# A change to a kernel

A Trainium2 kernel in Tile for eight cores. Each change is traced through the code before it is run; then its result is given, and at the end why.

## The inputs

From the reference program:

~~~python
kernel_name = 'mk_hybrid_d1_jaxref_r4_0cc6c8'
~~~

The reference program's inputs, by name, type and shape, before any split over the cores:

~~~text
L0_attn_a_hidden_states: bfloat16 [4, 1024, 512]
L0_attn_a_Wq: bfloat16 [512, 512]
L0_attn_a_Wk: bfloat16 [512, 512]
L0_attn_a_Wv: bfloat16 [512, 512]
L0_attn_a_Wo: bfloat16 [512, 512]
L0_attn_a_gamma: bfloat16 [32]
L0_attn_a_beta: bfloat16 [32]
L0_attn_b_Wqkv_w: bfloat16 [576, 512]
L0_attn_b_Wqkv_b: bfloat16 [576]
L0_attn_b_out_w: bfloat16 [512, 512]
L0_attn_b_out_b: bfloat16 [512]
L0_ffn_W_gate: bfloat16 [16, 512]
L0_ffn_W_qkv: bfloat16 [1536, 512]
~~~

## The kernel

This version passes the check below.

~~~python
import math
import concourse.bass as bass
import concourse.tile as tile
from concourse import mybir
from concourse.kernels.custom_comms.operand import DstId, remote_transfer
from concourse.libnrt import PhysicalAddress, get_dma_mask_from_physical, logical_to_physical_core_id
BF = mybir.dt.bfloat16
F32 = mybir.dt.float32
U32 = mybir.dt.uint32
ALU = mybir.AluOpType
ACTF = mybir.ActivationFunctionType
POOL = mybir.EngineType.Pool
SP = mybir.EngineType.SP
B, T, C, H, D = 4, 1024, 512, 16, 32
NJ = 4
NT = 8
NEG = -1.0e30
SQ = 4
SCALE = 1.0 / math.sqrt(D)
def input_shard_spec():
    return {}
def _popcount(m):
    return bin(m).count("1")
def kernel(tc: tile.TileContext, ins: dict, outs: list) -> None:
    nc = tc.nc
    out = outs[0]
    hs = ins["L0_attn_a_hidden_states"].rearrange("b t c -> (b t) c")
    wq_d, wk_d, wv_d, wo_d = (ins["L0_attn_a_" + n] for n in ("Wq", "Wk", "Wv", "Wo"))
    gamma_d, beta_d = ins["L0_attn_a_gamma"], ins["L0_attn_a_beta"]
    wbqkv_d, bbqkv_d = ins["L0_attn_b_Wqkv_w"], ins["L0_attn_b_Wqkv_b"]
    wbo_d, bbo_d = ins["L0_attn_b_out_w"], ins["L0_attn_b_out_b"]
    wg_d, wf_d = ins["L0_ffn_W_gate"], ins["L0_ffn_W_qkv"]
    ctxs = []
    def pool(**kw):
        cm = tc.tile_pool(**kw)
        p = cm.__enter__()
        ctxs.append(cm)
        return p
    const = pool(name="const", bufs=1)
    big = pool(name="big", bufs=1)
    work = pool(name="work", bufs=2)
    small = pool(name="small", bufs=4)
    pp = pool(name="pp", bufs=5)
    ps_s = pool(name="ps_s", bufs=2, space=bass.MemoryType.PSUM)
    ps_o = pool(name="ps_o", bufs=2, space=bass.MemoryType.PSUM)
    ps_w = pool(name="ps_w", bufs=2, space=bass.MemoryType.PSUM)
    def own_base(eng):
        pid = eng.partition_id()
        return eng.snap((pid // 2) * T + pid % 2)
    sp_own = own_base(nc.sync)
    def rows(i0, n):
        return hs[bass.ds(sp_own + 2 * i0, n, step=2), :]
    def t4(name):
        return big.tile([128, 4, C], BF, name=name, tag="t4", bufs=7)
    def ld_w(eng, dst, src):
        eng.dma_start(out=dst[:], in_=src.rearrange("(o p) c -> p o c", p=128))
    xres = [big.tile([128, C], BF, name="xres%d" % j) for j in range(NJ)]
    wk, wv, wq = t4("wk"), t4("wv"), t4("wq")
    grow = const.tile([1, 3, 4, D], BF, name="grow")
    def ld_row4(eng, i, src):
        eng.dma_start(out=grow[:, i, :, :], in_=src.rearrange("(o d) -> o d", o=1).unsqueeze(1).broadcast_to([1, 4, D]))
    ld_w(nc.scalar, wk, wk_d)
    nc.sync.dma_start(out=xres[0][:], in_=rows(0, 128))
    ld_row4(nc.scalar, 0, gamma_d)
    ld_row4(nc.scalar, 1, beta_d)
    ld_w(nc.scalar, wv, wv_d)
    nc.sync.dma_start(out=xres[1][:], in_=rows(128, 128))
    ld_w(nc.sync, wq, wq_d)
    nc.sync.dma_start(out=xres[2][:], in_=rows(256, 128))
    nc.sync.dma_start(out=xres[3][:], in_=rows(384, 128))
    wo = t4("wo")
    ld_w(nc.sync, wo, wo_d)
    wf = [t4("wf%d" % i) for i in range(3)]
    for i in range(3):
        ld_w(nc.sync, wf[i], wf_d[512 * i:512 * (i + 1), :])
    wg = big.tile([16, C], BF, name="wg")
    nc.sync.dma_start(out=wg[:], in_=wg_d[:, :])
    wb, wbo = t4("wb"), t4("wbo")
    wbkv = big.tile([64, C], BF, name="wbkv")
    bqrow = const.tile([1, C], BF, name="bqrow")
    bvrow = const.tile([1, D], BF, name="bvrow")
    borow = const.tile([1, C], BF, name="borow")
    nc.sync.dma_start(out=wbkv[:], in_=wbqkv_d[512:576, :])
    ld_row4(nc.sync, 2, bbqkv_d[512:544])
    nc.sync.dma_start(out=bqrow[:], in_=bbqkv_d[0:512].rearrange("(o d) -> o d", o=1))
    nc.sync.dma_start(out=bvrow[:], in_=bbqkv_d[544:576].rearrange("(o d) -> o d", o=1))
    nc.sync.dma_start(out=borow[:], in_=bbo_d.rearrange("(o d) -> o d", o=1))
    ld_w(nc.sync, wb, wbqkv_d[0:512, :])
    ld_w(nc.sync, wbo, wbo_d)
    ident = const.tile([128, 128], BF, name="ident")
    nc.gpsimd.memset(ident[:], 0.0)
    nc.gpsimd.affine_select(out=ident[:], in_=ident[:], compare_op=ALU.not_equal, fill=1.0,
                            base=0, pattern=[[-1, 128]], channel_multiplier=1)
    qbd = [big.tile([128, 4, 4, 128], BF, name="qbd%d" % i) for i in range(5)]
    ones_row = const.tile([1, 128], BF, name="ones_row")
    nc.vector.memset(ones_row[:], 1.0)
    mhalf = const.tile([128, 8], F32, name="mhalf")
    nc.gpsimd.memset(mhalf[:], -0.5)
    cen = const.tile([128, 128], BF, name="cen")
    cng = const.tile([128, 128], BF, name="cng")
    blk = const.tile([128, 4], BF, name="blk")
    nc.vector.memset(blk[:], 0.0)
    for g in range(4):
        nc.vector.memset(blk[32 * g:32 * g + 32, g:g + 1], 1.0 / 32)
    nc.vector.tensor_scalar(out=cen[:].rearrange("p (g d) -> p g d", g=4),
                            in0=blk[:].unsqueeze(2).broadcast_to([128, 4, 32]),
                            scalar1=-1.0, scalar2=None, op0=ALU.mult)
    nc.vector.tensor_tensor(out=cen[:], in0=cen[:], in1=ident[:], op=ALU.add)
    for i in range(5):
        nc.vector.memset(qbd[i][:], 0.0)
    def column(dst, i):
        ps = ps_w.tile([128, 1], F32, name="ps_col", tag="w")
        nc.tensor.matmul(ps[:], lhsT=grow[:, i, :, :].rearrange("o r d -> o (r d)"), rhs=ones_row[:, 0:1],
                         start=True, stop=True)
        nc.vector.tensor_copy(out=dst[:], in_=ps[:])
    gcolf = const.tile([128, 1], F32, name="gcolf")
    bcol = const.tile([128, 1], BF, name="bcol")
    bcolT = const.tile([128, 1], F32, name="bcolT")
    column(gcolf, 0)
    column(bcol, 1)
    nc.vector.tensor_scalar(out=cng[:], in0=cen[:], scalar1=gcolf[:, 0:1], scalar2=None, op0=ALU.mult)
    ps = ps_w.tile([128, 1], F32, name="ps_b", tag="w")
    nc.tensor.matmul(ps[:], lhsT=cen[:], rhs=bcol[:], start=True, stop=True)
    nc.vector.tensor_copy(out=bcolT[:], in_=ps[:])
    def transpose_w(dst, src, evac):
        for o0 in range(0, 4, 2):
            ps = ps_w.tile([128, 4, 2, 128], BF, name="ps_wt", tag="w")
            for o in range(2):
                for c in range(4):
                    nc.tensor.transpose(ps[:, c, o, :], src[:, o0 + o, c * 128:(c + 1) * 128], ident[:])
            evac(dst[:, :, o0 * 128:(o0 + 2) * 128], ps[:].rearrange("p c o k -> p c (o k)"))
            yield
    def act_copy(o, i):
        nc.scalar.copy(out=o, in_=i)
    def dve_copy(o, i):
        nc.vector.tensor_copy(out=o, in_=i)
    def centred_weights(dst, src):
        for o0 in range(0, 4, 2):
            ps = ps_s.tile([128, 2, 4, 128], F32, name="ps_cw", tag="S")
            for o in range(2):
                for c in range(4):
                    nc.tensor.matmul(ps[:, o, c, :], lhsT=src[:, o0 + o, c * 128:(c + 1) * 128], rhs=cng[:],
                                     start=True, stop=True)
            (act_copy, dve_copy)[o0 // 2](
                dst[:, :, o0 * 128:(o0 + 2) * 128].rearrange("p c (o k) -> p o c k", o=2), ps[:])
            yield
    def layer_norm_T(x_ap, xT):
        st = small.tile([128, 2, 6], F32, name="st", tag="st")
        mv = small.tile([128, 2], F32, name="mv", tag="mv")
        rs = small.tile([128, 1], F32, name="rs", tag="rs")
        ve = small.tile([128, 1], F32, name="ve", tag="ve")
        nb = small.tile([128, 1], F32, name="nb", tag="nb")
        for i in range(2):
            nc.vector.bn_stats(out=st[:, i, :], in_=x_ap[:, 256 * i:256 * i + 256])
        nc.vector.bn_aggr(out=mv[:], in_=st[:].rearrange("p a s -> p (a s)"))
        nc.vector.tensor_scalar(out=ve[:], in0=mv[:, 1:2], scalar1=1e-5, scalar2=None, op0=ALU.add)
        nc.gpsimd.tensor_tensor(out=rs[:], in0=ve[:], in1=mhalf[:, 0:1], op=ALU.pow)
        nc.vector.scalar_tensor_tensor(out=nb[:], in0=mv[:, 0:1], scalar=-1.0, in1=rs[:], op0=ALU.mult, op1=ALU.mult)
        yield
        xn = work.tile([128, C], BF, name="xn", tag="xn", bufs=3)
        nc.vector.tensor_scalar(out=xn[:], in0=x_ap, scalar1=rs[:, 0:1], scalar2=nb[:, 0:1], op0=ALU.mult, op1=ALU.add)
        yield
        transpose_x(xT, xn, 0, 4)
        yield
    def transpose_x(dst, src, c0, n):
        ps = ps_w.tile([128, n, 128], BF, name="ps_xt%d" % n, tag="w")
        for c in range(n):
            nc.tensor.transpose(ps[:, c, :], src[:, (c0 + c) * 128:(c0 + c + 1) * 128], ident[:])
        nc.vector.tensor_copy(out=dst[:, c0:c0 + n, :], in_=ps[:])
    def new_xT():
        return work.tile([128, 4, 128], BF, name="xT", tag="xT", bufs=3)
    def spread_q(l, j, qT):
        qb = qbd[(l * NJ + j) % 5]
        for g in range(4):
            (nc.gpsimd if g % 2 else nc.vector).tensor_copy(out=qb[32 * g:32 * g + 32, :, g, :],
                                                            in_=qT[32 * g:32 * g + 32, :, :])
    def proj_T(wT, xT, bias_row=None):
        ps = ps_w.tile([128, 4, 128], F32, name="ps_pj", tag="w")
        for m in range(4):
            for c in range(4):
                nc.tensor.matmul(ps[:, m, :], lhsT=wT[:, c, m * 128:(m + 1) * 128], rhs=xT[:, c, :],
                                 start=(c == 0), stop=(c == 3 and bias_row is None))
            if bias_row is not None:
                nc.tensor.matmul(ps[:, m, :], lhsT=bias_row[:, m * 128:(m + 1) * 128], rhs=ones_row[:],
                                 start=False, stop=True)
        return ps
    kT1 = [big.tile([128, 4, 4, 64], BF, name="kT1_%d" % j) for j in range(NJ)]
    V1 = [big.tile([128, 2, H, 33], BF, name="V1_%d" % j) for j in range(NJ)]
    kvT = [[big.tile([128, 4, 64], BF, name="kvT_%d_%d" % (l, j)) for j in range(NJ)] for l in range(1, 4)]
    Vx = [[big.tile([128, 2, 34], BF, name="Vx_%d_%d" % (l, j)) for j in range(NJ)] for l in range(1, 4)]
    G = [big.tile([128, 8, C], BF, name="G_%d" % j) for j in range(NJ)]
    shared = [kT1[j][:, :, 1:3, :] for j in range(NJ)] + [kvT[l][j][:, 1:3, :] for l in range(3) for j in range(NJ)]
    for v in V1 + [v for vs in Vx for v in vs]:
        vv = v[:].rearrange("p u h d -> p u (h d)") if len(v.shape) == 4 else v[:]
        shared += [vv[64:128, 0, :], vv[0:64, 1, :]]
    shared += [G[j][:, 1:8, :] for j in range(NJ)]
    def send_kv(cc, l, j):
        sem = cc.sems[l * NJ + j]
        n_inc = 0
        if l == 0:
            kk, vv = kT1[j], V1[j][:].rearrange("p u h d -> p u (h d)")
            pairs = [(kk[:, m, b, :], kk[:, m, a, :]) for m in range(4) for b, a in ((1, 0), (2, 3))]
        else:
            kk, vv = kvT[l - 1][j], Vx[l - 1][j][:]
            pairs = [(kk[:, 1, :], kk[:, 0, :]), (kk[:, 2, :], kk[:, 3, :])]
        pairs += [(vv[64:128, 0, :], vv[0:64, 0, :]), (vv[0:64, 1, :], vv[64:128, 1, :])]
        for arm in tc.SwitchCoreId([POOL], n=128):
            pa = arm.pa
            to = PhysicalAddress.from_phys(pa.phys ^ 1, node_id=arm.node_id_4)
            assert to.rid == pa.rid
            mask = get_dma_mask_from_physical(pa.phys, to.phys)
            engines = [e for e in range(16) if mask >> e & 1]
            k = min(len(pairs), len(engines))
            cut = [engines[i % k::k] for i in range(len(pairs))]
            n_inc = sum(len(es) for es in cut)
            cc.remote_dma_fused([
                remote_transfer(dst_ids=[DstId(rid=to.rid, pnc=to.pnc)], dma_engine_mask=sum(1 << e for e in es),
                                remote_sem=sem.sem, src=src, dst=dst) for es, (dst, src) in zip(cut, pairs)])
        acq = [kk[:, :, 1:3, :] if l == 0 else kk[:, 1:3, :], vv[64:128, 0, :], vv[0:64, 1, :]]
        cc.wait_inc(sem, n_inc, acquire=acq)
    wqT, wkT, wvT, woT = (big.tile([128, 4, C], BF, name=n, tag="wT4", bufs=4) for n in ("wqT", "wkT", "wvT", "woT"))
    wfT = big.tile([128, 4, 3 * C], BF, name="wfT")
    wgT = big.tile([128, 4, H], BF, name="wgT")
    wbkT = big.tile([128, 4, 4, D], BF, name="wbkT")
    wbvT = big.tile([128, 4, D], BF, name="wbvT")
    bk1 = const.tile([128, 1], F32, name="bk1")
    late = {}
    def prep_ffn():
        for i in (1, 2, 0):
            yield from transpose_w(wfT[:, :, i * C:(i + 1) * C], wf[i], dve_copy)
        ps = ps_w.tile([128, 4, H], BF, name="ps_g", tag="w")
        for c in range(4):
            nc.tensor.transpose(ps[:, c, :], wg[:, c * 128:(c + 1) * 128], ident[0:16, 0:16])
        nc.vector.tensor_copy(out=wgT[:], in_=ps[:])
        yield
    def prep_b():
        column(bk1, 2)
        late["wbT"] = big.tile([128, 4, C], BF, name="wbT", tag="wT4", bufs=4)
        yield from transpose_w(late["wbT"], wb, dve_copy)
        ps = ps_w.tile([128, 4, 64], BF, name="ps_kvt", tag="w")
        for c in range(4):
            nc.tensor.transpose(ps[:, c, :], wbkv[:, c * 128:(c + 1) * 128], ident[0:64, 0:64])
        kvt = work.tile([128, 4, 64], BF, name="kvt", tag="kg")
        nc.vector.tensor_copy(out=kvt[:], in_=ps[:])
        nc.gpsimd.tensor_copy(out=wbkT[:], in_=kvt[:, :, 0:32].unsqueeze(2).broadcast_to([128, 4, 4, 32]))
        nc.gpsimd.tensor_copy(out=wbvT[:], in_=kvt[:, :, 32:64])
        yield
        late["wboT"] = big.tile([128, 4, C], BF, name="wboT", tag="wT4", bufs=4)
        yield from transpose_w(late["wboT"], wbo, dve_copy)
    epsq = const.tile([128, NJ, H], F32, name="epsq")
    def var_heads(sq):
        ps = ps_w.tile([128, H], F32, name="ps_var", tag="w")
        for m in range(4):
            nc.tensor.matmul(ps[:, 4 * m:4 * m + 4], lhsT=sq[:, m, :], rhs=blk[:], start=True, stop=True)
        return ps
    def pre_a(cc, j):
        xT = new_xT()
        yield from layer_norm_T(xres[j][:], xT)
        ps = proj_T(wkT, xT)
        nc.vector.tensor_scalar(out=kT1[j][:, :, 0:4:3, :], in0=ps[:].rearrange("p m (u k) -> p m u k", u=2),
                                scalar1=bcolT[:, 0:1], scalar2=None, op0=ALU.add)
        sqk = work.tile([128, 4, 128], BF, name="sq", tag="sq")
        nc.scalar.activation(out=sqk[:], in_=ps[:], func=ACTF.Square, bias=bcolT[:, 0:1])
        yield
        ps = var_heads(sqk)
        rk2 = small.tile([128, H], F32, name="rk2", tag="rk2")
        nc.vector.tensor_scalar(out=rk2[:], in0=ps[:], scalar1=1e-5, scalar2=None, op0=ALU.add)
        nc.vector.reciprocal(out=rk2[:], in_=rk2[:])
        yield
        ps = ps_w.tile([128, H, 32], F32, name="ps_v", tag="w")
        for c in range(4):
            nc.tensor.matmul(ps[:].rearrange("p h d -> p (h d)"), lhsT=xT[:, c, :], rhs=wvT[:, c, :],
                             start=(c == 0), stop=(c == 3))
        for u in range(2):
            r = slice(64 * u, 64 * u + 64)
            nc.vector.tensor_tensor(out=V1[j][r, u, :, 0:32], in0=ps[r, :, :],
                                    in1=rk2[r, :].unsqueeze(2).broadcast_to([64, H, 32]), op=ALU.mult)
            nc.gpsimd.tensor_copy(out=V1[j][r, u, :, 32], in_=rk2[r, :])
        yield
        send_kv(cc, 0, j)
        ps = proj_T(wqT, xT)
        qT = work.tile([128, 4, 128], BF, name="qT", tag="qT", bufs=2)
        nc.vector.tensor_scalar(out=qT[:], in0=ps[:], scalar1=bcolT[:, 0:1], scalar2=None, op0=ALU.add)
        sqq = work.tile([128, 4, 128], BF, name="sq", tag="sq")
        nc.scalar.activation(out=sqq[:], in_=ps[:], func=ACTF.Square, bias=bcolT[:, 0:1])
        spread_q(0, j, qT)
        yield
        ps = var_heads(sqq)
        nc.vector.tensor_scalar(out=epsq[:, j, :], in0=ps[:], scalar1=1e-5, scalar2=3.2e-4, op0=ALU.add, op1=ALU.mult)
        yield
    def pre_ffn(cc, l, j, x):
        xT = new_xT()
        yield from layer_norm_T(x[:], xT)
        ps = ps_w.tile([128, H], F32, name="ps_gate", tag="w")
        for c in range(4):
            nc.tensor.matmul(ps[:], lhsT=xT[:, c, :], rhs=wgT[:, c, :], start=(c == 0), stop=(c == 3))
        lg = small.tile([128, H], F32, name="lg", tag="lg")
        nc.vector.tensor_copy(out=lg[:], in_=ps[:])
        mx = small.tile([128, 8], F32, name="mx", tag="mx")
        nc.vector.max(out=mx[:], in_=lg[:])
        ix = small.tile([128, 8], U32, name="ix", tag="ix")
        nc.vector.max_index(out=ix[:], in_max=mx[:], in_values=lg[:])
        nmx = small.tile([128, 1], F32, name="nmx", tag="nmx")
        nc.vector.tensor_scalar(out=nmx[:], in0=mx[:, 0:1], scalar1=-1.0, scalar2=None, op0=ALU.mult)
        eg = small.tile([128, H], F32, name="eg", tag="eg")
        sg = small.tile([128, 1], F32, name="sg", tag="sg")
        nc.scalar.activation(out=eg[:], in_=lg[:], func=ACTF.Exp, bias=nmx[:, 0:1], accum_out=sg[:])
        ixf = small.tile([128, 1], F32, name="ixf", tag="ixf")
        nc.vector.tensor_copy(out=ixf[:], in_=ix[:, 0:1])
        ind = small.tile([128, 2, H], F32, name="ind", tag="ind")
        nc.vector.tensor_scalar(out=ind[:, 0, :], in0=iota16[:], scalar1=ixf[:, 0:1], scalar2=None, op0=ALU.is_equal)
        yield
        nc.vector.reciprocal(out=sg[:], in_=sg[:])
        nc.vector.tensor_scalar(out=ind[:, 1, :], in0=ind[:, 0, :], scalar1=sg[:, 0:1], scalar2=None, op0=ALU.mult)
        kvm = work.tile([128, 2, H, D], BF, name="kvm", tag="kvm")
        for w in range(2):
            ps = ps_w.tile([128, H, D], F32, name="ps_kv", tag="w")
            for c in range(4):
                nc.tensor.matmul(ps[:].rearrange("p h d -> p (h d)"), lhsT=xT[:, c, :],
                                 rhs=wfT[:, c, (1 + w) * C:(2 + w) * C], start=(c == 0), stop=(c == 3))
            nc.vector.tensor_tensor(out=kvm[:, w, :, :], in0=ps[:],
                                    in1=ind[:, w, :].unsqueeze(2).broadcast_to([128, H, D]), op=ALU.mult)
            yield
        ps = ps_w.tile([128, 128], F32, name="ps_ks", tag="w")
        for m in range(4):
            nc.tensor.matmul(ps[:], lhsT=kvm[:, 0, 4 * m:4 * m + 4, :].rearrange("p h d -> p (h d)"), rhs=ident[:],
                             start=(m == 0), stop=(m == 3))
        kg = work.tile([128, 128], BF, name="kg", tag="kg")
        nc.vector.tensor_copy(out=kg[:], in_=ps[:])
        ps = ps_w.tile([128, D], F32, name="ps_vs", tag="w")
        for h in range(H):
            nc.tensor.matmul(ps[:], lhsT=ident[:], rhs=kvm[:, 1, h, :], start=(h == 0), stop=(h == H - 1))
        for u in range(2):
            r = slice(64 * u, 64 * u + 64)
            nc.vector.tensor_copy(out=Vx[l - 1][j][r, u, 0:32], in_=ps[r, :])
        yield
        ps = ps_w.tile([128, 2, 64], F32, name="ps_ks2", tag="w")
        nc.tensor.matmul(ps[:].rearrange("p u k -> p (u k)"), lhsT=rep[:], rhs=kg[:], start=True, stop=True)
        nc.vector.tensor_copy(out=kvT[l - 1][j][:, 0:4:3, :], in_=ps[:])
        send_kv(cc, l, j)
        yield
        ps = proj_T(wfT, xT)
        qT = work.tile([128, 4, 128], BF, name="qT", tag="qT", bufs=2)
        nc.vector.tensor_copy(out=qT[:], in_=ps[:])
        spread_q(l, j, qT)
        yield
    def pre_b(cc, l, j, x):
        xT = new_xT()
        yield from layer_norm_T(x[:], xT)
        ps = ps_w.tile([128, 2, 64], F32, name="ps_bk", tag="w")
        for c in range(4):
            nc.tensor.matmul(ps[:].rearrange("p u k -> p (u k)"), lhsT=wbkT[:, c, :, :].rearrange("p r d -> p (r d)"),
                             rhs=xT[:, c, :], start=(c == 0), stop=(c == 3))
        nc.vector.tensor_scalar(out=kvT[l - 1][j][:, 0:4:3, :], in0=ps[:], scalar1=bk1[:, 0:1], scalar2=None,
                                op0=ALU.add)
        ps = ps_w.tile([128, D], F32, name="ps_bv", tag="w")
        for c in range(4):
            nc.tensor.matmul(ps[:], lhsT=xT[:, c, :], rhs=wbvT[:, c, :], start=(c == 0), stop=False)
        nc.tensor.matmul(ps[:], lhsT=ones_row[:], rhs=bvrow[:], start=False, stop=True)
        for u in range(2):
            r = slice(64 * u, 64 * u + 64)
            nc.vector.tensor_copy(out=Vx[l - 1][j][r, u, 0:32], in_=ps[r, :])
        send_kv(cc, l, j)
        yield
        ps = proj_T(late["wbT"], xT, bqrow)
        qT = work.tile([128, 4, 128], BF, name="qT", tag="qT", bufs=2)
        nc.vector.tensor_copy(out=qT[:], in_=ps[:])
        spread_q(l, j, qT)
        yield
    def key_tiles(j):
        r = [(2 * j, 0, True), (2 * j + 1, 64, True)] + [(t, 0, False) for t in range(1, 2 * j)]
        return [(0, 0, False)] + r if j else r
    seq = []
    for l in range(4):
        for j in range(NJ):
            for c in range(2):
                tiles = key_tiles(j)
                for i, (t, q0, masked) in enumerate(tiles):
                    seq.append((l, j, c, t, q0, masked, i == 0, i == len(tiles) - 1))
    Ps = {}
    Os = {}
    xf = [big.tile([128, C], F32, name="x_%d" % j) for j in range(NJ)]
    ctxt = {}
    def scores(n):
        l, j, c, t, q0, masked, first, last = seq[n]
        qb = qbd[(l * NJ + j) % 5]
        u = t % 2
        S = ps_s.tile([128, 2, 4, 128], F32, name="S", tag="S")
        for mm in range(2):
            m = 2 * c + mm
            if l == 0:
                kt = kT1[t // 2][:, m, 2 * u:2 * u + 2, :]
            else:
                kt = kvT[l - 1][t // 2][:, 2 * u:2 * u + 2, :]
            nc.tensor.matmul(S[:, mm, :, q0:128], lhsT=kt.rearrange("p s k -> p (s k)"), rhs=qb[:, m, :, q0:128],
                             start=True, stop=True)
        P = pp.tile([128, 2, 4, 128], BF, name="P", tag="P")
        Sv, Pv = S[:, :, :, q0:128], P[:, :, :, q0:128]
        if l > 0:
            nc.scalar.activation(out=Pv, in_=Sv, func=ACTF.Exp, scale=SCALE)
        elif n % 4 < SQ:
            nc.scalar.activation(out=Pv, in_=Sv, func=ACTF.Square)
        else:
            R = pp.tile([128, 2, 4, 128], BF, name="R", tag="R", bufs=2)
            nc.vector.tensor_copy(out=R[:, :, :, q0:128], in_=Sv)
            nc.vector.tensor_tensor(out=Pv, in0=R[:, :, :, q0:128], in1=R[:, :, :, q0:128], op=ALU.mult)
        if masked:
            Pm = P[:, :, :, q0:q0 + 64].rearrange("p m g q -> p (m g) q")
            nc.vector.tensor_tensor(out=Pm, in0=Pm, in1=mask01[:, u, :].unsqueeze(1).broadcast_to([128, 8, 64]),
                                    op=ALU.mult)
        Ps[n] = P
    def values(n):
        l, j, c, t, q0, masked, first, last = seq[n]
        P = Ps.pop(n)
        if first:
            Os[l, j, c] = ps_o.tile([128, 8, 33], F32, name="o", tag="o")
        O = Os[l, j, c]
        for s in range(8):
            h = 8 * c + s
            v = V1[t // 2][:, t % 2, h, :] if l == 0 else Vx[l - 1][t // 2][:, t % 2, 0:33]
            nc.tensor.matmul(O[q0:128, s, :], lhsT=P[:, s // 4, s % 4, q0:128], rhs=v,
                             start=(first and s == 0), stop=(last and s == 7), skip_group_check=True)
    def normalise(l, j, c):
        O = Os.pop((l, j, c))
        z = small.tile([128, 8], F32, name="z", tag="z")
        if l == 0:
            nc.vector.tensor_tensor(out=z[:], in0=O[:, :, 32], in1=epsq[:, j, 8 * c:8 * c + 8], op=ALU.add)
            nc.vector.reciprocal(out=z[:], in_=z[:])
        else:
            nc.vector.reciprocal(out=z[:], in_=O[:, :, 32])
        cols = slice(256 * c, 256 * c + 256)
        if l % 2 == 0:
            if c == 0:
                ctxt[l, j] = work.tile([128, C], BF, name="ctx", tag="ctx")
            dst = ctxt[l, j][:, cols]
        else:
            y = work.tile([128, 256], F32, name="y", tag="y")
            dst = y[:]
        nc.vector.tensor_tensor(out=dst.rearrange("p (h d) -> p h d", h=8), in0=O[:, :, 0:32],
                                in1=z[:].unsqueeze(2).broadcast_to([128, 8, 32]), op=ALU.mult)
        if l % 2 == 1:
            out_ap = G[j][:, 0, cols] if l == 3 else xf[j][:, cols]
            nc.gpsimd.tensor_tensor(out=out_ap, in0=xf[j][:, cols], in1=y[:], op=ALU.add)
    cTs = {}
    def ctx_half(l, j, c):
        if c == 0:
            cTs[l, j] = work.tile([128, 4, 128], BF, name="cT", tag="cT")
        transpose_x(cTs[l, j], ctxt[l, j], 2 * c, 2)
        yield
    def out_proj(l, j):
        cT = cTs[l, j]
        ps = ps_w.tile([128, C], F32, name="ps_op", tag="w")
        w = woT if l == 0 else late["wboT"]
        for c in range(4):
            nc.tensor.matmul(ps[:], lhsT=cT[:, c, :], rhs=w[:, c, :], start=(c == 0), stop=(c == 3 and l == 0))
        if l == 2:
            nc.tensor.matmul(ps[:], lhsT=ones_row[:], rhs=borow[:], start=False, stop=True)
        nc.vector.tensor_tensor(out=xf[j][:], in0=ps[:], in1=xres[j][:] if l == 0 else xf[j][:], op=ALU.add)
        yield
    def finish_out(cc, k, j, c0, c1):
        sem = cc.sems[4 * NJ + k]
        outv = out.rearrange("b (j q p2) c -> j q b p2 c", j=NJ, p2=2)
        for arm in tc.SwitchCoreId([POOL, SP], n=512):
            lg = arm.logical
            chip = lg - lg % 8
            rank0 = PhysicalAddress.from_phys(
                logical_to_physical_core_id(chip, arm.node_id_4, trn_type="TRN2"), node_id=arm.node_id_4)
            r = lg % 8
            if r == 0:
                n = 0
                for q in range(1, 8):
                    ph = logical_to_physical_core_id(chip + q, arm.node_id_4, trn_type="TRN2")
                    n += _popcount(get_dma_mask_from_physical(ph, rank0.phys))
                cc.wait_inc(sem, n, acquire=[G[j][:, 1:8, c0:c1]])
                for b in range(4):
                    nc.sync.dma_start(out=outv[j, :, b, :, c0:c1], in_=G[j][:, 2 * b:2 * b + 2, c0:c1])
            else:
                cc.remote_dma(G[j][:, r, c0:c1], G[j][:, 0, c0:c1], remote_sem=sem, pid=rank0.pnc,
                              routing_id=rank0.rid, dma_engine_mask=get_dma_mask_from_physical(arm.pa.phys, rank0.phys))
    masks = const.tile([128, 2, 2, 64], BF, name="masks")
    mask01 = const.tile([128, 2, 64], BF, name="mask01")
    rep = const.tile([128, 128], BF, name="rep")
    iota16 = const.tile([128, H], F32, name="iota16")
    def late_constants():
        nc.gpsimd.memset(masks[:], 1.0)
        for par in range(2):
            for u in range(2):
                for half in range(2):
                    mv = masks[64 * half:64 * half + 64, par, u, :]
                    nc.gpsimd.affine_select(out=mv, in_=mv, compare_op=ALU.is_ge, fill=0.0,
                                            base=0 if half == u else par - 1, pattern=[[1, 64]], channel_multiplier=-1)
        pl_par = nc.gpsimd.snap(nc.gpsimd.partition_id() % 2)
        nc.gpsimd.tensor_copy(out=mask01[:], in_=masks[:, bass.ds(pl_par, 1), :, :].rearrange("p o u q -> p (o u) q"))
        for k in range(1, 4):
            nc.gpsimd.tensor_tensor(out=rep[:, 0:32], in0=rep[:, 0:32] if k > 1 else ident[:, 0:32],
                                    in1=ident[:, 32 * k:32 * k + 32], op=ALU.add)
        for g in range(1, 4):
            nc.gpsimd.tensor_copy(out=rep[:, 32 * g:32 * g + 32], in_=rep[:, 0:32])
        nc.gpsimd.iota(iota16[:], pattern=[[1, H]], base=0, channel_multiplier=0, allow_small_or_imprecise_dtypes=True)
        for l in range(3):
            for j in range(NJ):
                for u in range(2):
                    nc.gpsimd.memset(Vx[l][j][64 * u:64 * u + 64, u, 32:34], 1.0)
    bg = []
    def push(key, *gens):
        def chain():
            for g in gens:
                yield from g
        bg.append((key, chain()))
    def step():
        if not bg:
            return False
        try:
            next(bg[0][1])
        except StopIteration:
            bg.pop(0)
            return step()
        return True
    def ensure(key):
        while any(k == key for k, _ in bg):
            try:
                next(bg[0][1])
            except StopIteration:
                bg.pop(0)
    with tc.collective(replica_groups=[list(range(8))], shared_outs=shared, sems=4 * NJ + 5) as cc:
        def drain(*gens):
            gens = list(gens)
            while gens:
                for g in list(gens):
                    try:
                        next(g)
                    except StopIteration:
                        gens.remove(g)
        p0, p1 = pre_a(cc, 0), pre_a(cc, 1)
        for g in (p0, p0, p0):
            next(g)
        late_constants()
        drain(centred_weights(wkT, wk))
        drain(transpose_w(wvT, wv, act_copy))
        for g in (p1, p1, p1):
            next(g)
        drain(centred_weights(wqT, wq))
        drain(p0, p1)
        for j in (2, 3):
            push((0, j), pre_a(cc, j))
        push("wo", transpose_w(woT, wo, dve_copy))
        push("ffn", prep_ffn())
        def done(l, j, c):
            normalise(l, j, c)
            if l % 2 == 0:
                gens = [ctx_half(l, j, c)]
                if c == 1:
                    gens.append(out_proj(l, j))
            else:
                gens = []
            if l == 3:
                if j < 3:
                    if c == 1:
                        finish_out(cc, j, j, 0, C)
                else:
                    finish_out(cc, 3 + c, 3, 256 * c, 256 * c + 256)
                return
            if c == 1:
                gens.append(pre_b(cc, l + 1, j, xf[j]) if l == 1 else pre_ffn(cc, l + 1, j, xf[j]))
                push((l + 1, j), *gens)
            elif gens:
                push(None, *gens)
            if (l, j, c) == (0, 3, 1):
                push("b", prep_b())
        N = len(seq)
        LAG = 3
        for n in range(-LAG, N):
            if n + LAG < N:
                l, j, c, first = seq[n + LAG][0], seq[n + LAG][1], seq[n + LAG][2], seq[n + LAG][6]
                if first and c == 0 and (l, j) not in ((0, 0), (0, 1)):
                    ensure((l, j))
                scores(n + LAG)
            if n >= 0:
                values(n)
                if seq[n][7]:
                    done(*seq[n][:3])
                step()
                step()
    for cm in reversed(ctxs):
        cm.__exit__(None, None, None)
~~~

## The check

Each version is built for the chip and then run in the instruction-level simulator with its race detector on. The run must end, and the outputs must be finite and agree with the reference within bounds. A version can fail by a data race, a semaphore race, a deadlock, NaN or inf, wrong values, a read of memory that it has not written, or a refusal by the build. The simulator fills memory that was never written with NaN and refuses most reads of bytes that still belong to an earlier tile. Tile gives a tile its slot at its first write; tiles of one tag take their slots in the order in which the code first writes them, while other ready work may be reordered; a deadlock over slots is found when the kernel is built. The race detector takes semaphore waits and drains, with what follows from them, as order. Queue order serves between TensorE's matmuls and transposes, except in the row-tile case below; on another engine it does not order a compute instruction's write after an earlier compute instruction's read, whatever the distance. It also counts as data races, when nothing orders them, two engines on one PSUM bank and 32-partition quadrant, reads included; two matmuls from different row tiles of one tiling mode into one bank and quadrant; and two Pool instructions in which different Q7 cores both read or both write the same 16 partitions, the cores being counted from each operand's start partition. A wait on an engine's compute instruction covers its earlier compute instructions. Most reads of SBUF or PSUM bytes last written under another tensor's name are refused, padding included.

## Change 1, to the kernel above

~~~diff
--- before.py
+++ after.py
@@ -1,4 +1,5 @@
 import math
+from contextlib import nullcontext
 import concourse.bass as bass
 import concourse.tile as tile
 from concourse import mybir
@@ -15,7 +16,6 @@
 NJ = 4
 NT = 8
 NEG = -1.0e30
-SQ = 4
 SCALE = 1.0 / math.sqrt(D)
 def input_shard_spec():
     return {}
@@ -40,9 +40,8 @@
     big = pool(name="big", bufs=1)
     work = pool(name="work", bufs=2)
     small = pool(name="small", bufs=4)
-    pp = pool(name="pp", bufs=5)
-    ps_s = pool(name="ps_s", bufs=2, space=bass.MemoryType.PSUM)
-    ps_o = pool(name="ps_o", bufs=2, space=bass.MemoryType.PSUM)
+    pp = pool(name="pp", bufs=7)
+    ps_s = pool(name="ps_s", bufs=3, space=bass.MemoryType.PSUM)
     ps_w = pool(name="ps_w", bufs=2, space=bass.MemoryType.PSUM)
     def own_base(eng):
         pid = eng.partition_id()
@@ -91,7 +90,7 @@
     nc.gpsimd.memset(ident[:], 0.0)
     nc.gpsimd.affine_select(out=ident[:], in_=ident[:], compare_op=ALU.not_equal, fill=1.0,
                             base=0, pattern=[[-1, 128]], channel_multiplier=1)
-    qbd = [big.tile([128, 4, 4, 128], BF, name="qbd%d" % i) for i in range(5)]
+    qTs = {}
     ones_row = const.tile([1, 128], BF, name="ones_row")
     nc.vector.memset(ones_row[:], 1.0)
     mhalf = const.tile([128, 8], F32, name="mhalf")
@@ -106,8 +105,6 @@
                             in0=blk[:].unsqueeze(2).broadcast_to([128, 4, 32]),
                             scalar1=-1.0, scalar2=None, op0=ALU.mult)
     nc.vector.tensor_tensor(out=cen[:], in0=cen[:], in1=ident[:], op=ALU.add)
-    for i in range(5):
-        nc.vector.memset(qbd[i][:], 0.0)
     def column(dst, i):
         ps = ps_w.tile([128, 1], F32, name="ps_col", tag="w")
         nc.tensor.matmul(ps[:], lhsT=grow[:, i, :, :].rearrange("o r d -> o (r d)"), rhs=ones_row[:, 0:1],
@@ -169,11 +166,9 @@
         nc.vector.tensor_copy(out=dst[:, c0:c0 + n, :], in_=ps[:])
     def new_xT():
         return work.tile([128, 4, 128], BF, name="xT", tag="xT", bufs=3)
-    def spread_q(l, j, qT):
-        qb = qbd[(l * NJ + j) % 5]
-        for g in range(4):
-            (nc.gpsimd if g % 2 else nc.vector).tensor_copy(out=qb[32 * g:32 * g + 32, :, g, :],
-                                                            in_=qT[32 * g:32 * g + 32, :, :])
+    def new_qT(l, j):
+        qTs[l, j] = work.tile([128, 4, 128], BF, name="qT", tag="qT", bufs=5)
+        return qTs[l, j]
     def proj_T(wT, xT, bias_row=None):
         ps = ps_w.tile([128, 4, 128], F32, name="ps_pj", tag="w")
         for m in range(4):
@@ -279,11 +274,10 @@
         yield
         send_kv(cc, 0, j)
         ps = proj_T(wqT, xT)
-        qT = work.tile([128, 4, 128], BF, name="qT", tag="qT", bufs=2)
+        qT = new_qT(0, j)
         nc.vector.tensor_scalar(out=qT[:], in0=ps[:], scalar1=bcolT[:, 0:1], scalar2=None, op0=ALU.add)
         sqq = work.tile([128, 4, 128], BF, name="sq", tag="sq")
         nc.scalar.activation(out=sqq[:], in_=ps[:], func=ACTF.Square, bias=bcolT[:, 0:1])
-        spread_q(0, j, qT)
         yield
         ps = var_heads(sqq)
         nc.vector.tensor_scalar(out=epsq[:, j, :], in0=ps[:], scalar1=1e-5, scalar2=3.2e-4, op0=ALU.add, op1=ALU.mult)
@@ -340,9 +334,8 @@
         send_kv(cc, l, j)
         yield
         ps = proj_T(wfT, xT)
-        qT = work.tile([128, 4, 128], BF, name="qT", tag="qT", bufs=2)
+        qT = new_qT(l, j)
         nc.vector.tensor_copy(out=qT[:], in_=ps[:])
-        spread_q(l, j, qT)
         yield
     def pre_b(cc, l, j, x):
         xT = new_xT()
@@ -363,9 +356,8 @@
         send_kv(cc, l, j)
         yield
         ps = proj_T(late["wbT"], xT, bqrow)
-        qT = work.tile([128, 4, 128], BF, name="qT", tag="qT", bufs=2)
+        qT = new_qT(l, j)
         nc.vector.tensor_copy(out=qT[:], in_=ps[:])
-        spread_q(l, j, qT)
         yield
     def key_tiles(j):
         r = [(2 * j, 0, True), (2 * j + 1, 64, True)] + [(t, 0, False) for t in range(1, 2 * j)]
@@ -382,43 +374,50 @@
     xf = [big.tile([128, C], F32, name="x_%d" % j) for j in range(NJ)]
     ctxt = {}
     def scores(n):
-        l, j, c, t, q0, masked, first, last = seq[n]
-        qb = qbd[(l * NJ + j) % 5]
-        u = t % 2
-        S = ps_s.tile([128, 2, 4, 128], F32, name="S", tag="S")
-        for mm in range(2):
-            m = 2 * c + mm
-            if l == 0:
-                kt = kT1[t // 2][:, m, 2 * u:2 * u + 2, :]
+        l, j, c = seq[n][:3]
+        qT = qTs[l, j]
+        S = [ps_s.tile([128, 4, 2, 128], F32, name="S", tag="S") for _ in range(2)]
+        prev = None
+        for rnd in range(2):
+            for g, i in ((1, 1), (3, 1), (0, 0), (2, 0)) if rnd == 0 else ((0, 1), (2, 1), (1, 0), (3, 0)):
+                t, q0 = seq[n + i][3:5]
+                u, tj = t % 2, t // 2
+                r = slice(32 * g, 32 * g + 32)
+                with tc.issue_after(prev) if prev is not None else nullcontext():
+                    if l == 0:
+                        for mm in range(2):
+                            prev = nc.tensor.matmul(
+                                S[i][:, g, mm, q0:128],
+                                lhsT=kT1[tj][r, 2 * c + mm, 2 * u:2 * u + 2, :].rearrange("p s k -> p (s k)"),
+                                rhs=qT[r, 2 * c + mm, q0:128], start=True, stop=True).ins
+                    else:
+                        prev = nc.tensor.matmul(
+                            S[i][:, g, :, q0:128],
+                            lhsT=kvT[l - 1][tj][r, 2 * u:2 * u + 2, :].rearrange("p s k -> p (s k)"),
+                            rhs=qT[r, 2 * c:2 * c + 2, q0:128], start=True, stop=True).ins
+        for i in range(2):
+            t, q0, masked = seq[n + i][3:6]
+            P = pp.tile([128, 4, 2, 128], BF, name="P", tag="P")
+            Sv, Pv = S[i][:, :, :, q0:128], P[:, :, :, q0:128]
+            if l > 0:
+                nc.scalar.activation(out=Pv, in_=Sv, func=ACTF.Exp, scale=SCALE)
             else:
-                kt = kvT[l - 1][t // 2][:, 2 * u:2 * u + 2, :]
-            nc.tensor.matmul(S[:, mm, :, q0:128], lhsT=kt.rearrange("p s k -> p (s k)"), rhs=qb[:, m, :, q0:128],
-                             start=True, stop=True)
-        P = pp.tile([128, 2, 4, 128], BF, name="P", tag="P")
-        Sv, Pv = S[:, :, :, q0:128], P[:, :, :, q0:128]
-        if l > 0:
-            nc.scalar.activation(out=Pv, in_=Sv, func=ACTF.Exp, scale=SCALE)
-        elif n % 4 < SQ:
-            nc.scalar.activation(out=Pv, in_=Sv, func=ACTF.Square)
-        else:
-            R = pp.tile([128, 2, 4, 128], BF, name="R", tag="R", bufs=2)
-            nc.vector.tensor_copy(out=R[:, :, :, q0:128], in_=Sv)
-            nc.vector.tensor_tensor(out=Pv, in0=R[:, :, :, q0:128], in1=R[:, :, :, q0:128], op=ALU.mult)
-        if masked:
-            Pm = P[:, :, :, q0:q0 + 64].rearrange("p m g q -> p (m g) q")
-            nc.vector.tensor_tensor(out=Pm, in0=Pm, in1=mask01[:, u, :].unsqueeze(1).broadcast_to([128, 8, 64]),
-                                    op=ALU.mult)
-        Ps[n] = P
+                nc.scalar.activation(out=Pv, in_=Sv, func=ACTF.Square)
+            if masked:
+                Pm = P[:, :, :, q0:q0 + 64].rearrange("p g m q -> p (g m) q")
+                nc.vector.tensor_tensor(out=Pm, in0=Pm, in1=mask01[:, t % 2, :].unsqueeze(1).broadcast_to([128, 8, 64]),
+                                        op=ALU.mult)
+            Ps[n + i] = P
     def values(n):
         l, j, c, t, q0, masked, first, last = seq[n]
         P = Ps.pop(n)
         if first:
-            Os[l, j, c] = ps_o.tile([128, 8, 33], F32, name="o", tag="o")
+            Os[l, j, c] = ps_w.tile([128, 8, 33], F32, name="o", tag="w")
         O = Os[l, j, c]
         for s in range(8):
             h = 8 * c + s
             v = V1[t // 2][:, t % 2, h, :] if l == 0 else Vx[l - 1][t // 2][:, t % 2, 0:33]
-            nc.tensor.matmul(O[q0:128, s, :], lhsT=P[:, s // 4, s % 4, q0:128], rhs=v,
+            nc.tensor.matmul(O[q0:128, s, :], lhsT=P[:, s % 4, s // 4, q0:128], rhs=v,
                              start=(first and s == 0), stop=(last and s == 7), skip_group_check=True)
     def normalise(l, j, c):
         O = Os.pop((l, j, c))
@@ -568,18 +567,19 @@
             if (l, j, c) == (0, 3, 1):
                 push("b", prep_b())
         N = len(seq)
-        LAG = 3
-        for n in range(-LAG, N):
+        LAG = 4
+        for n in range(-LAG, N, 2):
             if n + LAG < N:
                 l, j, c, first = seq[n + LAG][0], seq[n + LAG][1], seq[n + LAG][2], seq[n + LAG][6]
                 if first and c == 0 and (l, j) not in ((0, 0), (0, 1)):
                     ensure((l, j))
                 scores(n + LAG)
             if n >= 0:
-                values(n)
-                if seq[n][7]:
-                    done(*seq[n][:3])
-                step()
-                step()
+                for i in (n, n + 1):
+                    values(i)
+                    if seq[i][7]:
+                        done(*seq[i][:3])
+                    step()
+                    step()
     for cm in reversed(ctxs):
         cm.__exit__(None, None, None)
~~~

### Trace

1. The hunks in order.
- Imports: `nullcontext` is added and `SQ` is removed.
- Pools: `pp` goes from 5 to 7 buffers, `ps_s` from 2 to 3, and `ps_o` is removed.
- `qbd`, its memsets and `spread_q` go. `qTs` and `new_qT` come in, with tag `qT` at 5 buffers, used by `pre_a`, `pre_ffn` and `pre_b`.
- `scores` handles two key tiles per call. It issues 32-row matmuls into two tiles `S` of `[128, 4, 2, 128]`, chained by `tc.issue_after`. The `R` branch goes.
- `values`: `O` moves to tag `w` of `ps_w`, and the `P` index becomes `s % 4, s // 4`.
- Main loop: `LAG` becomes 4 with stride 2.

2. PSUM space. One `S` tile holds 4·2·128·4 = 4096 bytes per partition, which is two banks. Three of them take six banks and the two `w` slots take two, so eight of eight are used. `O` is 8·33·4 = 1056 bytes and fits one bank. `centred_weights` uses the same 4 KiB shape under tag `S`. This closes.

3. SBUF. `qbd` returned 5·4 KiB. `qT` grows from 2 KiB to 5 KiB. `pp` was 5·2 KiB of `P` plus 2·2 KiB of `R`, and is now 7·2 KiB, the same. The total falls.

4. Do pairs stay inside one `(l, j, c)`? `key_tiles(0)` gives 2 entries. For j = 1, 2, 3 there are 1 + 2 + (2j − 1) = 4, 6 and 8. All are even, so N = 4·2·20 = 160. The loop runs from n = −4 in steps of 2, so `scores(0)` covers 0 and 1, and `values` starts at n = 0 after `scores(4)`. At a middle trip, n = 80, `scores(84)` comes first. The last `scores` is at n = 154, for 158 and 159, and the last `values` are 158 and 159. Every `Ps` entry is written before it is popped.

5. Who writes `qTs[l, j]` before the read? (0,0) and (0,1) come from `drain(p0, p1)`, and later ones from `ensure((l, j))` before `scores`. Their `push` happens in `done(l - 1, j, 1)`, far ahead. For `scores` of (1,0), that was the end of (0,0). With five slots, the writer of (l+1, j) needs the slot of (l, j−1), whose scores are all already issued when it is pushed. No slot cycle follows.

6. Is the arithmetic the same? Previously the block-diagonal `qb` left only partitions 32g to 32g+31 contributing to head g. Now `kT1[tj][r, ...]` and `qT[r, ...]` contract exactly those. For l > 0, `rep` or `wbkT` replicates the key over the four groups, so slice `r` holds it. `S[i][:, g, mm]` is head 4·mm + g of the half, and `P[:, s % 4, s // 4]` picks that same head. The merge `p g m q -> p (g m) q` has steps 256 and 128, and a mask shared by all heads fits it. For q0 = 64 only columns 64 to 127 are written and read. Values agree.

7. Are the operands legal? `lhsT` and `rhs` both start at 32g, which is 0, 32, 64 or 96, with K = 32 and M = 128. The Trainium skill's TensorE page allows these row starts. The output is at most 256 fp32, at byte 1024·g of the tile, so it never crosses a bank.

8. Can `O` on tag `w` deadlock? `O` keeps one slot from its `first` to `normalise`. Between those, `step()` takes other `w` tiles, such as `ps_pj`, `ps_var` and `ps_ks`. Each is evacuated before its generator yields, so they pass one at a time through the second slot. Their inputs were all issued earlier in code order, so that order is feasible with two slots.

9. `P` slots: after `scores(n + 4)` the live entries are n to n+5, six of seven. For `S`, the second tile of a new pair waits for an earlier exponential or square, which needs only earlier matmuls and `P` slots freed by earlier `values`. No cycle appears.

10. Which banks do the row tiles write? `S[i][:, g, ...]` at byte 1024·g puts g = 0 and 1 in the tile's first bank and g = 2 and 3 in its second. Round 0 issues (g, i) = (1,1), (3,1), (0,0), (2,0): four row tiles, four different banks. Round 1 issues (0,1), (2,1), (1,0), (3,0), each into a bank the other row tile of its pair wrote in round 0. M = 128 means every write covers all four quadrants. So row tile 1 and row tile 0 both write the first bank of `S[1]`, in one 32-row tiling mode. The same holds for 3 and 2 in its second bank and for both banks of `S[0]`.

11. What orders (1,1) before (0,1)? The only link written is `with tc.issue_after(prev)`, which records NoSync edges. That fixes issue order and makes no wait. Tile gives two TensorE instructions queue order only, with row tiles of one bank named as the exception. Both results go to disjoint columns, so there is no data dependence between them either.

12. Could a wait arise anyway? The `activation` over `Sv` waits on TensorE, but only after both rounds. A slot wait before the first write of `S[0]` concerns the previous owner's readers, not (1,1). No drain stands between the rounds, and nothing on another engine consumes round 0 before round 1 writes.

13. Does the rotation of groups help? (0,1) shares row tile 0 with (0,0), which was issued after (1,1). The TensorE page of the Trainium skill says matmuls start and end in program order, so on silicon (0,1) probably begins after (1,1) has ended. (1,0) is issued after (0,1), so it probably begins after (0,0) has ended. The rotation looks built for that timing. The check, however, takes waits and drains as order and excludes queue order across row tiles. The link (1,1) to (0,0) is itself across row tiles, so the chain has no counted first link. The PSUM page says different row tiles may not access one bank at the same time and leaves the synchronisation to software. Suspicion confirmed.

14. Does it happen on the first call? `scores(0)` is l = 0, with (t, q0) = (0, 0) and (1, 64). (1,1) writes columns 64 to 127 of group 1 for both `mm`, then (0,1) writes group 0 of the same bank. The pair is present there, and again in every later call.

15. Remaining places. `kT1` and `kvT` remote halves are still acquired by `cc.wait_inc`, with no change in `send_kv`. Removing `spread_q` removes Pool and Vector copies whose only consumer was `qb`, so no wait is orphaned.

16. Weighing: space, slots, indices and values all close. What stays open is the pair of row tiles per bank of `S`, ordered only by the queue and NoSync edges, from the first `scores` call onwards. The forecast is a data race of the PSUM row-tile kind. The doubt is whether the detector credits the same-row-tile chain of step 13 as order.

Verdict before the run: it fails with a data race (chance of passing: 32 in 100).

### Result

The version failed with a data race.

~~~text
concourse.bass_interp.WorkerRaceCondition: Worker process crashed during simulation: 4 (exit code 1)
Worker 4 raised bass_rust.PsumBankConflict: PSUM bank conflict (core 3): PE WRITE(S_778) and the earlier PE WRITE(S_778) both use PSUM bank 0, partitions 0-31, and nothing orders them: the earlier instruction is PE instruction #282 and engine PE is only synchronized with PE instructions through #246. PSUM collision: two Tensor Engine matmuls from different row tiles (stationary operands at SBUF partitions 32 and 0, tiling mode 32x128) write the same PSUM bank quadrant (partitions 0-127 and 0-127) without ordering. The PE array runs different row tiles of one tiling mode concurrently; on trn2 t [cut]
Prior Instruction I-780 :  PE Matmult out=[dt.float32@S_778_set+448:[[1024, 128], [1, 64]]] in=[dt.bfloat16@qT_610_set+16576:[[512, 32], [1, 64]], dt.bfloat16@kT1_0_189_set+33152:[[1024, 32], [1, 128]]] start_tensor_calc=True stop_tensor_calc=True tile_size=(32, 128) tile_position=(32, 0) ldweights=False  layer=timed_kernel
Current Instruction I-787 :  PE Matmult out=[dt.float32@S_778_set+64:[[1024, 128], [1, 64]]] in=[dt.bfloat16@qT_610_set+64:[[512, 32], [1, 64]], dt.bfloat16@kT1_0_189_set+128:[[1024, 32], [1, 128]]] start_tensor_calc=True stop_tensor_calc=True tile_size=(32, 128) tile_position=(0, 0) ldweights=False  layer=timed_kernel
Prior Instruction Traceback:
File "kernel.py", line 576, in kernel
scores(n + LAG)
File "kernel.py", line 389, in scores
prev = nc.tensor.matmul(
Current Instruction Traceback:
File "kernel.py", line 576, in kernel
sco
~~~

## Trying a fix

Steps 10 and 11 found it. Prior I-780 writes `S_778` at +448 (g = 1, mm = 1) from row tile 32; I-787 writes +64 (g = 0) from row tile 0. Both use bank 0, and PE is synchronized only through #246, not #282. Each g needs its own bank.

~~~diff
--- before.py
+++ after.py
@@ -377,5 +377,5 @@
         l, j, c = seq[n][:3]
         qT = qTs[l, j]
-        S = [ps_s.tile([128, 4, 2, 128], F32, name="S", tag="S") for _ in range(2)]
+        S = [ps_s.tile([128, 2, 2, 2, 128], F32, name="S", tag="S") for _ in range(2)]
         prev = None
         for rnd in range(2):
@@ -388,10 +388,10 @@
                         for mm in range(2):
                             prev = nc.tensor.matmul(
-                                S[i][:, g, mm, q0:128],
+                                S[g // 2][:, g % 2, i, mm, q0:128],
                                 lhsT=kT1[tj][r, 2 * c + mm, 2 * u:2 * u + 2, :].rearrange("p s k -> p (s k)"),
                                 rhs=qT[r, 2 * c + mm, q0:128], start=True, stop=True).ins
                     else:
                         prev = nc.tensor.matmul(
-                            S[i][:, g, :, q0:128],
+                            S[g // 2][:, g % 2, i, :, q0:128],
                             lhsT=kvT[l - 1][tj][r, 2 * u:2 * u + 2, :].rearrange("p s k -> p (s k)"),
                             rhs=qT[r, 2 * c:2 * c + 2, q0:128], start=True, stop=True).ins
@@ -399,9 +399,10 @@
             t, q0, masked = seq[n + i][3:6]
             P = pp.tile([128, 4, 2, 128], BF, name="P", tag="P")
-            Sv, Pv = S[i][:, :, :, q0:128], P[:, :, :, q0:128]
-            if l > 0:
-                nc.scalar.activation(out=Pv, in_=Sv, func=ACTF.Exp, scale=SCALE)
-            else:
-                nc.scalar.activation(out=Pv, in_=Sv, func=ACTF.Square)
+            for a in range(2):
+                Sv, Pv = S[a][:, :, i, :, q0:128], P[:, 2 * a:2 * a + 2, :, q0:128]
+                if l > 0:
+                    nc.scalar.activation(out=Pv, in_=Sv, func=ACTF.Exp, scale=SCALE)
+                else:
+                    nc.scalar.activation(out=Pv, in_=Sv, func=ACTF.Square)
             if masked:
                 Pm = P[:, :, :, q0:q0 + 64].rearrange("p g m q -> p (g m) q")
~~~

Each g now owns one 2 KiB bank holding both key tiles, so only one row tile writes a bank before its readers release the slot. Three `S` tiles still take six banks, and `P` keeps its layout. Each key tile needs two activations. The new risk is the first key tile's activation beside the second's matmuls in that bank; Tile's same-bank tracking should order them. A hidden slot deadlock on tag `w` remains possible but unlikely. Chance of passing: 83 in 100.

The patched version passed the check.

The run confirms that one bank per group removes the race, with `S` still at six banks; the version was not run on a chip. The patch cures the fault by placement and adds no wait between row tiles. It keeps the paired key tiles and the rotation. It gives up one activation per key tile for two, and the slot of `S[0]` is now freed only after the second key tile's activation.

## Why change 1 failed

The deciding rule is in the message and on the Trainium skill's PSUM page: row tiles of one tiling mode that write one bank and quadrant need software ordering, which a NoSync edge does not give. Before the change, each score matmul contracted all 128 partitions against `qb`, so no two 32-row tiles met in a bank of `S`.

The page calls such simultaneous writes real collisions. Whether the round order happens to keep these apart on a chip is not run and not settled.

The trace in hindsight. Steps 10, 11, 12 and 14 decided it. Step 5 is false in "Their `push` happens in `done(l - 1, j, 1)`": (0,2) and (0,3) are pushed by `for j in (2, 3):` with `push((0, j), pre_a(cc, j))`. Step 3 is false in "plus 2·2 KiB of `R`": with `SQ = 4` the test `n % 4 < SQ` always holds, so `R` was never allocated and `pp` grows from 10 to 14 KiB; the total still falls. Step 13 is loose in "The link (1,1) to (0,0)": the chain runs (1,1), (3,1), (0,0), and both links cross row tiles. The doubt left in step 16 is settled: the detector does not take the shared row tile 0 of (0,0) and (0,1) as ordering (1,1) before (0,1). Step 8's claim that `O` fits on tag `w` is borne out by the build of the patched version.

To carry over. When a change splits a matmul into row tiles, work out the bank of each output from its byte offset and check that no two row tiles of one tiling mode write one bank and quadrant without a wait or a drain between them; issue order or `tc.issue_after` does not supply it.
